# Spectral cross-attention followed by a top-two mixture-of-experts feed-forward layer

A Trainium2 kernel in raw Bass, and a series of changes to it. Each change is traced through the code, then its result is given.

The kernel normalises 2048 tokens and, for eight groups of two 128-token tiles, runs a Fourier transform (`dft`), projections (`project`) and an inverse transform (`inverse`) on the tensor engine, with a separate path for the Nyquist terms in banks 6 and 7. The scalar engine moves PSUM results to SBUF, the vector engine multiplies spectra and adds residuals, and the Pool engine forms `sums` in a ring of `SUMS = 3` slots. A gate then picks two of eight experts per token, and lists of rows are built so that each 256-row tile belongs to one expert. Pool gathers tile rows from `xn_dram` and scatters the results to `y_dram`, while tensor, scalar and vector engines run the expert layers in loops bounded by `bounds`. Every engine has its own program, and counting semaphores alone order them.

## The inputs

The reference program's inputs, by name, type and shape:

~~~text
x: float32 [32, 64, 128]
ctx_1024: float32 [32, 64, 128]
L0_xattn_Wq: float32 [128, 128]
L0_xattn_bq: float32 [128]
L0_xattn_Wk: float32 [128, 128]
L0_xattn_bk: float32 [128]
L0_xattn_Wv: float32 [128, 128]
L0_xattn_bv: float32 [128]
L0_ffn_gate_w: float32 [128, 8]
L0_ffn_gate_b: float32 [8]
L0_ffn_w1: float32 [8, 128, 1024]
L0_ffn_b1: float32 [8, 1024]
L0_ffn_w2: float32 [8, 512, 128]
L0_ffn_b2: float32 [8, 128]
~~~

## The kernel

This version passes the check below. Parts that the changes do not touch are left out, as marked.

~~~python
from contextlib import ExitStack
import numpy as np
import concourse.bass as bass
from concourse import mybir
F32 = mybir.dt.float32
F32R = mybir.dt.float32r
BF16 = mybir.dt.bfloat16
I32 = mybir.dt.int32
ALU = mybir.AluOpType
ACT = mybir.ActivationFunctionType
AX = mybir.AxisListType.X
P = 128
BATCH, SEQ, D = 32, 64, 128
TOK = BATCH * SEQ
NT = TOK // P
G = NT // 2
SLOTS = SEQ // 2
E = 8
FF = 512
FC = FF // P
CH = 2
XT = 256
MAX_TILES = (CH * TOK - E) // XT + E
HALVES = XT // P
AHEAD = 3
NCOL = HALVES * (MAX_TILES + AHEAD)
HOT_STARTS = (0, NT // 4, NT // 2, NT - NT // 4, NT - NT // 8)
HOT_PARTS = tuple(zip(HOT_STARTS, HOT_STARTS[1:] + (NT,)))
QUAD = D // 4
SUMS = 3
TURNS = (range(0, 4), range(4, 8), range(8, 12), range(12, 14), range(14, NT))
NEG = -3.0e38
LN_EPS = 1e-5
BACK = ((0, 3), (3, 8), (8, 13), (13, NT))
LOGISTIC_R, LOGISTIC_N = 3.9, 10
NYQ_SCALE = float(np.exp(3j * 1.5 * np.arctan(np.log(SLOTS + 1e-10))).real) / SEQ
BF16_ONE = 0x3F80
_W = [("ident", 128), ("fwd", 2 * 128), ("alt", 2 * 2), ("wave", 1), ("dc", 3 * 128),
# ... lines 39 to 44 left out
NCONST = _at
NFIRST = COL["inv"][0]
FROM_RE = {(0, 0, 0): (0, 1), (0, 0, 1): (2, 1), (1, 0, 0): (2, -1), (1, 0, 1): (0, 1),
           (0, 1, 0): (1, 1), (0, 1, 1): (3, 1), (1, 1, 0): (3, 1), (1, 1, 1): (1, -1)}
FROM_IM = {(0, 0, 0): (1, -1), (0, 0, 1): (3, -1), (1, 0, 0): (3, -1), (1, 0, 1): (1, 1),
           (0, 1, 0): (0, 1), (0, 1, 1): (2, 1), (1, 1, 0): (2, -1), (1, 1, 1): (0, 1)}
def constants():
# ... lines 52 to 56 left out
    def put(name, v):
        c[:, COL[name][0]:COL[name][1]] = np.asarray(v, np.float64).reshape(P, -1)
# ... lines 59 to 83 left out
    put("wave", np.tile(1.0 + 0.1 * wave, 2))
# ... lines 85 to 87 left out
    put("iota", np.tile(np.arange(P), (P, 1)))
    put("pcol", np.arange(P)[:, None] + P * np.arange(CH)[None, :])
    put("rev", np.tile(E - np.arange(E), (P, 1)))
    put("steps", np.tile(XT * np.arange(E), (P, 1)))
# ... lines 92 to 105 left out
class Steps:
    def __init__(self, eng, sem):
        self.eng, self.sem, self.n, self.base = eng, sem, 0, 0
    def done(self, ins):
        ins.then_inc(self.sem, 1)
        self.n += 1
    def settle(self):
        self.eng.wait_ge(self.sem, self.base + self.n)
    def enter(self, at, per_body):
        self.start, self.per_body = self.n, per_body
        self.base, self.n = self.start + at * per_body, 0
    def leave(self, times):
        assert self.n == self.per_body, (self.n, self.per_body)
        self.base, self.n = 0, self.start + times * self.per_body
def build(nc, x, ctx_in, wq, bq, wk, bk, wv, bv, gate_w, gate_b, w1, b1, w2, b2, cst, nyq, out, mem_scale):
    xn_dram = nc.dram_tensor("xn_rows", [TOK, D], F32, kind="Internal").ap()
    y_rows = CH * TOK + P * NCOL
    y_dram = nc.dram_tensor("y_rows", [y_rows, D], F32, kind="Internal").ap()
    tiles = lambda ap: ap.rearrange("(t p) d -> p t d", p=P)
    x_t, ctx_t, out_t, xn_t = tiles(x), tiles(ctx_in), tiles(out), tiles(xn_dram)
    with ExitStack() as ctx:
        def sb(name, shape, dt=F32):
            return ctx.enter_context(nc.sbuf_tensor(name, shape, dt))
        def sem(name):
            return ctx.enter_context(nc.semaphore(name))
# ... lines 131 to 180 left out
        logit2 = sb("logit2", [P, NT, E])
        rt = sums[:].rearrange("p a b -> p (a b)")[:, 0:6 * NT * E].rearrange("p (n t e) -> p n t e", n=6, e=E)
        hot = sb("hot", [P, CH, NT, E])
        chosen = sb("chosen", [P, E, NT])
# ... lines 185 to 190 left out
        ones_b = sb("ones_b", [P, P], BF16)
        bounds = sb("bounds", [P, E], I32)
        slot = sb("slot", [P, CH * NT])
        slot_i = sb("slot_i", [P, 3, CH * NT], I32)
        slot_f = sb("slot_f", [P, 2, CH * NT], BF16)
        iota_b = sb("iota_b", [P, P], BF16)
        hot_lo = shared_a[:].bitcast(BF16).rearrange("p (n q) -> p n q", q=P)
        hot_hi = basis[:].rearrange("p s m d -> p (s m d)")[:, 0:CH * NT * NCOL // 2].bitcast(BF16).rearrange(
            "p (n c) -> p n c", c=NCOL)
        hot_val = shared_b[:].bitcast(BF16).rearrange("p (n a c) -> p n a c", a=2, c=NCOL)
        by_choice = lambda ap: ap.rearrange("p (j t) a c -> p j t a c", j=CH)
        row = sb("row", [P, 6, NCOL])
        lists_all = sb("lists_all", [P, MAX_TILES + 2 * AHEAD, 2, HALVES], I32)
        taken, taken_a = sb("taken", [1, 2]), sb("taken_a", [1, 1])
        lists_now = sb("lists_now", [P, 2, 2, HALVES], I32)
        xg, y_sb = spec[:, 0], spec[:, 1]
        xT_hi = sb("xT_hi", [P, XT], F32R)
        xT_lo = sb("xT_lo", [P, XT], F32R)
        act, silu = prod1, prod2[:, 0]
        x_now = sb("x_now", [P, HALVES, D])
        y_in = xq[:].rearrange("p j t d -> p (j t) d").rearrange("p (t j) d -> p t j d", j=CH)
        x1T = res = ctx_sb
        x1T_bank = lambda t: t // 4 if t < NT - 2 else 0
        bank = ctx.enter_context(nc.psum_tensor("bank", [P, 8, 512], F32))
        def C(name, rows=P):
            return const[0:rows, COL[name][0]:COL[name][1]]
        def mat_steps(half, m2):
            h = half[:].rearrange("p (i q) (r c d) -> p i q r c d", i=2, r=2, d=QUAD)
            m = m2[:].rearrange("p i r (c d) -> p i (r c) d", d=QUAD)
            return ((m[:, 0, 0:2], h[:, 0, 0, 0], h[:, 0, 1, 1], ALU.subtract),
                    (m[:, 0, 2:4], h[:, 0, 0, 1, ::-1], h[:, 0, 1, 0, ::-1], ALU.add),
                    (m[:, 1, 2:4], h[:, 1, 0, 1], h[:, 1, 1, 0], ALU.add),
                    (m[:, 1, 0], h[:, 1, 0, 0, 1], h[:, 1, 1, 1, 1], ALU.subtract),
                    (m[:, 1, 1], h[:, 1, 1, 1, 0], h[:, 1, 0, 0, 0], ALU.subtract))
        def sum_steps(m2, s):
            n0, n1 = (m2[:, i].rearrange("p r (c d) -> p (r c) d", d=QUAD) for i in range(2))
            at = s.rearrange("p (n d) -> p n d", d=QUAD)
            pairs = lambda n: n.rearrange("p (r c) d -> p r c d", r=2)
            add = s[:, 0:6 * QUAD].rearrange("p (r c d) -> p r c d", r=2, d=QUAD)[:, :, 0:3:2]
            return ((add, pairs(n0), pairs(n1), ALU.add),
                    (at[:, 6:9:2], n1[:, 0:2], n0[:, 0:2], ALU.subtract),
                    (at[:, 1:8:6][:, ::-1], n0[:, 2:4], n1[:, 2:4], ALU.subtract))
# ... lines 233 to 235 left out
        w1_in = [sem(f"w1_in{i}") for i in range(4)]
        ident_ready, bias_split, warm_ready, w1_first_hi = (sem(n) for n in ("ident_ready", "bias_split", "warm_ready", "w1_first_hi"))
        w2_in, nyq_in, padded, nyq_split, casts_ready = (sem(n) for n in ("w2_in", "nyq_in", "padded", "nyq_split", "casts_ready"))
        w_turned, basis_ready, parts_ready, bias_ready, b1_turned, b1_ready = (
            sem(n) for n in ("w_turned", "basis_ready", "parts_ready", "bias_ready", "b1_turned", "b1_ready"))
        v_step, p_step, a_step = sem("v_step"), sem("p_step"), sem("a_step")
        var_ready, sd_ready, norm_ready, exp_ready, scale_ready = (
            sem(n) for n in ("var_ready", "sd_ready", "norm_ready", "exp_ready", "scale_ready"))
        q_ready, nyq_dft, nyq_spec, nyq_proj, nyq_q, nyq_sums = (
            sem(n) for n in ("q_ready", "nyq_dft", "nyq_spec", "nyq_proj", "nyq_q", "nyq_sums"))
        q_basis_ready, last_sums = sem("q_basis_ready"), sem("last_sums")
        dft_done, spec_ready, qk_done, v_done, prod1_ready, half1_ready, prod2_ready, half2_ready, sums_ready, att_done, x1_ready = (
            sem(n) for n in ("dft_done", "spec_ready", "qk_done", "v_done", "prod1_ready", "half1_ready", "prod2_ready",
                             "half2_ready", "sums_ready", "att_done", "x1_ready"))
        var2_ready, sd2_ready, scale2_ready, xn_ready, xn_out, x1_turned, x1T_ready, gate_done = (
            sem(n) for n in ("var2_ready", "sd2_ready", "scale2_ready", "xn_ready", "xn_out", "x1_turned",
                             "x1T_ready", "gate_done"))
        gap_ready, gap_exp, rowsum_ready, counted, bounds_ready, hot_hi_ready, hot_p_ready, hot_c_ready, hots_ready, listed, rows_ready = (
            sem(n) for n in ("gap_ready", "gap_exp", "rowsum_ready", "counted", "bounds_ready", "hot_hi_ready", "hot_p_ready", "hot_c_ready", "hots_ready",
                             "listed", "rows_ready"))
        gathered = [[sem(f"gathered{par}{h}") for h in range(HALVES)] for par in range(2)]
        scattered = [[sem(f"scattered{par}{h}") for h in range(HALVES)] for par in range(2)]
        x_moved, xT_turned, xT_hi_ready, xT_ready, up_done, silu_ready, act_ready, down_done, y_ready = (
            sem(n) for n in ("x_moved", "xT_turned", "xT_hi_ready", "xT_ready", "up_done", "silu_ready", "act_ready", "down_done", "y_ready"))
        lists_taken = sem("lists_taken")
        y_in_s = [sem(f"y_in{c}") for c in range(4)]
        p_ready, second_ready, res_ready, out_done = (sem(n) for n in ("p_ready", "second_ready", "res_ready", "out_done"))
        block = ctx.enter_context(nc.Block())
        @block.sync
        def _(sp):
            for c in range(2):
                sp.dma_start(x_sb[:, 8 * c:8 * c + 8, :], x_t[:, 8 * c:8 * c + 8, :]).then_inc(x_in[c], 16)
            sp.dma_start(ctx_sb[:], ctx_t).then_inc(ctx_in_s, 16)
            sp.wait_ge(x_in[1], 16)
            sp.dma_start(w1_pair[0], w1[0:2].rearrange("e d h -> d e h")).then_inc(w1_in[0], 16)
            sp.dma_start(const[:, NFIRST:], cst[:, NFIRST:]).then_inc(rest_in, 16)
            sp.dma_start(nyq_inv, nyq).then_inc(nyq_in, 16)
            def load_w1(i):
                sp.dma_start(w1_pair[i], w1[2 * i:2 * i + 2].rearrange("e d h -> d e h")).then_inc(w1_in[i], 16)
            load_w1(1)
            sp.dma_start(b2_sb[:].rearrange("p e d -> p (e d)"),
                         b2.rearrange("e d -> (e d)").partition_broadcast(P)).then_inc(small_in, 16)
            sp.dma_start(w2_sb[:], w2.rearrange("e (c f) d -> f (e c) d", f=P)).then_inc(w2_in, 16)
            sp.wait_ge(x1_ready, G)
            load_w1(2)
            for c in range(4):
                sp.wait_ge(xn_ready, 4 * (c + 1))
                sp.dma_start(xn_t[:, 4 * c:4 * c + 4, :], q_sb[:, 4 * c:4 * c + 4, :]).then_inc(xn_out, 16)
            sp.wait_ge(xn_out, 64)
            load_w1(3)
            sp.wait_ge(bounds_ready, 1)
            last = sp.value_load(bounds[0:1, E - 1:E], min_val=E, max_val=MAX_TILES)
            for h in range(HALVES):
                sp.wait_ge(scattered[0][h], ((last + 1) // 2) * 16 + 16)
                sp.wait_ge(scattered[1][h], (last // 2) * 16 + 32)
            sp.wait_ge(w1_ready, E)
            y_back = y_dram[0:CH * TOK].rearrange("(p t j) d -> p t j d", t=NT, j=CH)
            for c, (first, end) in enumerate(BACK):
                sp.dma_start(y_in[:, first:end], y_back[:, first:end]).then_inc(y_in_s[c], 16)
            for c, (first, end) in enumerate(BACK):
                sp.wait_ge(res_ready, c + 1)
                sp.dma_start(out_t[:, first:end, :], res[:, first:end, :]).then_inc(out_done, 16)
            sp.wait_ge(out_done, 64)
        @block.scalar
        def _(a):
# ... lines 301 to 316 left out
            def to_basis(m, table):
                for (r, ri, c), (part, sign) in table.items():
                    at = r * 128 + ri * 64 + c * QUAD
                    nc.scalar.activation(basis[:, :, m, at:at + QUAD], turned[:, :, part * QUAD:(part + 1) * QUAD],
                                         ACT.Copy, scale=float(sign)).then_inc(basis_ready, 1)
            to_basis(0, FROM_RE)
            to_basis(1, FROM_IM)
            def high_part(e):
                if e % 2 == 0:
                    a.wait_ge(w1_in[e // 2], 16)
                nc.scalar.activation(w1_hi[:, e, :], w1_pair[e // 2][:, e % 2, :], ACT.Copy).then_inc(w1_hi_ready, 1)
            a.wait_ge(scale_ready, 1)
            def normalise(tiles):
                for t in tiles:
                    nc.scalar.activation(q_sb[:, t, :], x_sb[:, t, :], ACT.Identity,
                                         bias=tok[:, 10, t:t + 1], scale=tok[:, 9, t:t + 1]).then_inc(q_ready, 1)
            def keep_spectra(g, par):
                a.wait_ge(dft_done, g + 1)
                nc.scalar.activation(spec[:, par].rearrange("p s r n -> p (s r n)"), bank[:, par, :],
                                     ACT.Copy).then_inc(spec_ready, 1)
            def keep_q(g, par):
                a.wait_ge(qk_done, g + 1)
                nc.scalar.activation(q_basis[:, par, :], bank[:, 2 + par, 0:256], ACT.Copy).then_inc(q_basis_ready, 1)
# ... lines 340 to 345 left out
            keep_q(1, 1)
            a.wait_ge(nyq_dft, 1)
            nc.scalar.activation(spec_n[:], bank[:, 7, 0:2 * BATCH], ACT.Copy).then_inc(nyq_spec, 1)
            keep_spectra(2, 0)
            a.wait_ge(nyq_proj, 1)
            nc.scalar.activation(q_n[:], bank[0:BATCH, 6, 0:128], ACT.Copy).then_inc(nyq_q, 1)
            nc.scalar.activation(kv_n[:, 0], bank[0:BATCH, 6, 256:512], ACT.Copy).then_inc(nyq_q, 1)
            nc.scalar.activation(kv_n[:, 1], bank[0:BATCH, 7, 128:384], ACT.Copy).then_inc(nyq_q, 1)
            for g in range(2, G - 2):
                keep_q(g, g % 2)
# ... lines 356 to 359 left out
                if g == 3:
                    a.wait_ge(rest_in, 16)
                    for dst, name in ((tri_b, "tri"), (ones_b, "ones"), (iota_b, "iota")):
                        nc.scalar.activation(dst[:], C(name), ACT.Copy).then_inc(casts_ready, 1)
            keep_q(G - 2, 0)
            keep_spectra(G - 1, 1)
            keep_q(G - 1, 1)
            nc.scalar.activation(taken_a[:], C("pcol", 1)[:, 0:1], ACT.Sqrt)
            def keep_x1T(n, tiles):
                a.wait_ge(x1_turned, n)
                k = len(tiles)
                nc.scalar.activation(x1T[:, tiles[0]:tiles[0] + k, :].rearrange("p t n -> p (t n)"),
                                     bank[:, x1T_bank(tiles[0]), 0:k * P], ACT.Copy).then_inc(x1T_ready, 1)
# ... lines 373 to 382 left out
            for j in range(CH):
                n = slice(j * NT, (j + 1) * NT)
                a.wait_ge(hot_hi_ready, j + 1)
                nc.scalar.activation(hot_val[:, n, 0, :], hot_hi[:, n], ACT.Copy, scale=C("pcol")[:, j:j + 1]).then_inc(hot_p_ready, 1)
            for t in range(NT):
                nc.scalar.activation(by_choice(hot_val)[:, :, t, 1, :], hot_hi.rearrange("p (j t) c -> p j t c", j=CH)[:, :, t, :],
# ... lines 389 to 392 left out
            def keep_xT_hi(n):
                a.wait_ge(xT_turned, n + 1)
                nc.scalar.activation(xT_hi[:], bank[:, 4, 0:XT], ACT.Copy).then_inc(xT_hi_ready, 1)
            a.wait_ge(bounds_ready, 1)
            ends = [a.value_load(bounds[0:1, e:e + 1], min_val=e + 1, max_val=MAX_TILES) for e in range(E)]
            keep_xT_hi(0)
# ... lines 399 to 413 left out
        def _(v):
            st = Steps(v, v_step)
            def op(fn, *args, **kw):
                if st.n:
                    st.settle()
                st.done(fn(*args, **kw))
            tt, ts, stt, cp = nc.vector.tensor_tensor, nc.vector.tensor_scalar, nc.vector.scalar_tensor_tensor, nc.vector.tensor_copy
            def ln_moments(part):
                me, mo, ve, vo = (stats[:, part, j] for j in (1, 4, 2, 5))
                st.done(tt(tok[:, 0, part], me, mo, ALU.add))
                st.done(tt(tok[:, 1, part], me, mo, ALU.subtract))
                st.done(tt(tok[:, 2, part], ve, vo, ALU.add))
                st.settle()
                st.done(ts(tok[:, 0, part], tok[:, 0, part], 0.5, None, ALU.mult))
                st.done(tt(tok[:, 1, part], tok[:, 1, part], tok[:, 1, part], ALU.mult))
                op(stt, tok[:, 1, part], tok[:, 1, part], D / 4.0, tok[:, 2, part], ALU.mult, ALU.add)
                st.settle()
                st.done(ts(tok[:, 2, part], tok[:, 1, part], 1.0 / D, LN_EPS, ALU.mult, ALU.add))
                return ts(tok[:, 1, part], tok[:, 1, part], 1.0 / D, None, ALU.mult)
            def ln_rstd(part):
                st.done(nc.vector.reciprocal(tok[:, 4, part], tok[:, 3, part]))
                op(tt, tok[:, 5, part], tok[:, 4, part], tok[:, 4, part], ALU.mult)
                op(tt, tok[:, 5, part], tok[:, 5, part], tok[:, 2, part], ALU.mult)
                op(ts, tok[:, 5, part], tok[:, 5, part], -0.5, 1.5, ALU.mult, ALU.add)
                op(tt, tok[:, 4, part], tok[:, 4, part], tok[:, 5, part], ALU.mult)
# ... lines 439 to 474 left out
            def low_part(e):
                if e < 2:
                    v.wait_ge(w1_first_hi, e + 1)
                else:
                    v.wait_ge(w1_hi_ready, e - 1)
                tt(w1_lo[:, e, :], w1_pair[e // 2][:, e % 2, :], w1_hi[:, e, :].bitcast(F32), ALU.subtract).then_inc(w1_ready, 1)
# ... lines 481 to 487 left out
            def multiply(left, right, prod, rows=P):
                n = prod.shape[1]
                for j in range(2):
                    l = left[:, :, j * QUAD:(j + 1) * QUAD].unsqueeze(2).to_broadcast([rows, n, 4, QUAD])
                    r = right[:, 128 * j:128 * j + 128].rearrange("p (m c) -> p m c", c=QUAD).unsqueeze(
                        1).to_broadcast([rows, n, 4, QUAD])
                    o = prod[:, :, 128 * j:128 * j + 128].rearrange("p n (m c) -> p n m c", c=QUAD)
                    last = tt(o, l, r, ALU.mult)
                return last
            def combine(half, dst):
                h = half[:].rearrange("p (i q) n -> p i q n", i=2)
                st.done(tt(dst[:, :, 0, :], h[:, :, 0, 0:64], h[:, :, 1, 64:128], ALU.subtract))
                st.done(tt(dst[:, :, 1, :], h[:, :, 0, 64:128], h[:, :, 1, 0:64], ALU.add))
            def residual(g, par):
                v.wait_ge(att_done, g + 1)
                pair = bass.ds(2 * g, 2)
                tt(x1_sb[:, pair, :], x_sb[:, pair, :], bank[:, 6 + par, 0:256].rearrange("p (t d) -> p t d", t=2),
                   ALU.add).then_inc(x1_ready, 1)
            def residual_stats(g):
                v.wait_ge(x1_ready, g + 1)
                for j in range(2):
                    st.done(nc.vector.bn_stats(stats[:, bass.ds(2 * g + j, 1), :], x1_sb[:, bass.ds(2 * g + j, 1), :]))
            def add_halves(prod, half):
                st.done(tt(half[:], prod[:, :, 0:128], prod[:, :, 128:256], ALU.add))
# ... lines 512 to 534 left out
            def split_nyquist():
                v.wait_ge(nyq_sums, 4)
                st.done(ts(nyq_parts[0:BATCH], sums_n[:], NYQ_SCALE, None, ALU.mult))
                op(stt, nyq_rest[:], sums_n[:], NYQ_SCALE, nyq_parts[0:BATCH], ALU.mult, ALU.subtract)
                op(cp, nyq_mid[:], nyq_rest[:])
                st.settle()
                cp(nyq_parts[BATCH:2 * BATCH], nyq_mid[:]).then_inc(nyq_split, 1)
                tt(nyq_parts[2 * BATCH:3 * BATCH], nyq_rest[:], nyq_mid[:], ALU.subtract).then_inc(nyq_split, 1)
# ... lines 543 to 574 left out
            def choose(src, best, onehot):
                op(nc.vector.tensor_reduce, best, src, AX, ALU.max)
                op(tt, rt[:, 0], src, over_e(best), ALU.is_equal)
                op(tt, rt[:, 1], rt[:, 0], rev, ALU.mult)
                op(nc.vector.tensor_reduce, tok[:, 14, :], rt[:, 1], AX, ALU.max)
                op(tt, onehot, rev, over_e(tok[:, 14, :]), ALU.is_equal)
# ... lines 581 to 598 left out
            op(tt, ex[:, 3, :], ex[:, 2, :], ex[:, 1, :], ALU.subtract)
            cp(bounds[:], ex[:, 2, :]).then_inc(bounds_ready, 1)
            op(stt, ex[:, 4, :], ex[:, 3, :], float(XT), bank[:, 3, 0:E], ALU.mult, ALU.add)
            op(tt, slot_e[:], ranks[:], chosen[:], ALU.subtract)
# ... lines 603 to 614 left out
            st.settle()
            v.wait_ge(casts_ready, 3)
            for j in range(CH):
                n = slice(j * NT, (j + 1) * NT)
# ... lines 619 to 635 left out
            st.settle()
            ts(lists_all[:, 0:MAX_TILES + AHEAD, 0, :], by_tile(row[:, 4, :]), 0.0, None, ALU.max).then_inc(rows_ready, 1)
            op(ts, row[:, 5, :], row[:, 5, :], float(NT), -1.0, ALU.mult, ALU.add)
            op(tt, row[:, 5, :], row[:, 5, :], bank[:, 7, NCOL:2 * NCOL], ALU.add)
            op(stt, row[:, 2, :], row[:, 3, :], (CH * NT - 1.0 / P) / CH, row[:, 5, :], ALU.mult, ALU.add)
            st.settle()
            stt(lists_all[:, AHEAD:, 1, :], by_tile(row[:, 2, :]), float(CH), by_tile(row[:, 1, :]), ALU.mult, ALU.add).then_inc(rows_ready, 1)
            def keep_xT(n):
                v.wait_ge(xT_hi_ready, n + 1)
                tt(xT_lo[:], bank[:, 4, 0:XT], xT_hi[:].bitcast(F32), ALU.subtract).then_inc(xT_ready, 1)
            def move_x(n):
                cp(x_now[:], xg[:, bass.ds(n % 2, 1)].rearrange("p o h d -> p (o h) d")).then_inc(x_moved, 1)
            def end_of(e):
                return v.value_load(bounds[0:1, e:e + 1], min_val=e + 1, max_val=MAX_TILES)
            v.wait_ge(bounds_ready, 1)
            ends = [end_of(0), end_of(1)]
            v.wait_ge(w1_ready, 2)
            for e in range(2, 4):
                low_part(e)
            for h in range(HALVES):
                v.wait_ge(gathered[0][h], 16)
            move_x(0)
            keep_xT(0)
            for h in range(HALVES):
                v.wait_ge(gathered[1][h], 16)
            move_x(1)
            ends.append(end_of(2))
            for e in range(E):
                with v.Fori(ends[e - 1] if e else 0, ends[e]) as t:
                    v.wait_ge(down_done, t + 1)
                    for c in range(FC):
# ... lines 667 to 670 left out
                    v.wait_ge(down_done, t + 2)
                    for h in range(HALVES):
                        v.wait_ge(scattered[0][h], (t // 2) * 16 + 16)
                        v.wait_ge(scattered[1][h], ((t + 1) // 2) * 16 + 16)
                    tt(y_sb[:, bass.ds(t % 2, 1)].rearrange("p o h d -> p (o h) d"), bank[:, 5:7, 0:D],
                       b2_sb[:, e:e + 1, :].to_broadcast([P, HALVES, D]), ALU.add).then_inc(y_ready, 1)
                    for h in range(HALVES):
                        v.wait_ge(gathered[0][h], (t // 2) * 16 + 32)
                        v.wait_ge(gathered[1][h], ((t + 1) // 2) * 16 + 16)
                    move_x(t + 2)
                if e < 4:
                    low_part(e + 4)
                if e + 3 < E:
                    ends.append(end_of(e + 3))
            v.wait_ge(gap_exp, 1)
            op(ts, tok[:, 5, :], tok[:, 13, :], 1.0, None, ALU.add)
            op(nc.vector.reciprocal, tok[:, 6, :], tok[:, 5, :])
            st.settle()
            tt(tok[:, 7, :], tok[:, 13, :], tok[:, 6, :], ALU.mult).then_inc(p_ready, 1)
            st.settle()
            for c, (first, end) in enumerate(BACK):
                v.wait_ge(y_in_s[c], 16)
                for t in range(first, end):
                    st.done(stt(res[:, t, :], y_in[:, t, 0, :], tok[:, 6, t:t + 1], x1_sb[:, t, :], ALU.mult, ALU.add))
                st.settle()
                v.wait_ge(second_ready, end)
                tt(res[:, first:end, :], res[:, first:end, :], y_in[:, first:end, 1, :], ALU.add).then_inc(res_ready, 1)
        @block.gpsimd
        def _(p):
            st = Steps(p, p_step)
            tt = nc.gpsimd.tensor_tensor
            p.wait_ge(bias_in, 48)
            copy = nc.gpsimd.tensor_copy
            def chain(fn, *args):
                if st.n:
                    st.settle()
                st.done(fn(*args))
# ... lines 708 to 712 left out
            def finish(g):
# ... lines 714 to 720 left out
                if g >= SUMS:
                    p.wait_ge(att_done, g - SUMS + 1)
                add, sub_re, sub_im = sum_steps(mat2, sums[:, at])
                st.done(tt(*add))
# ... lines 725 to 728 left out
            def product_n(left, right):
                for j in range(2):
                    l = left[:, :, j * QUAD:(j + 1) * QUAD].unsqueeze(2).to_broadcast([BATCH, 2, 4, QUAD])
                    r = right[:, 128 * j:128 * j + 128].rearrange("p (m c) -> p m c", c=QUAD).unsqueeze(
                        1).to_broadcast([BATCH, 2, 4, QUAD])
                    st.done(tt(prod_n[:, :, 128 * j:128 * j + 128].rearrange("p n (m c) -> p n m c", c=QUAD), l, r, ALU.mult))
                st.settle()
                st.done(tt(half_n[:], prod_n[:, :, 0:128], prod_n[:, :, 128:256], ALU.add))
                st.settle()
            def combine_n(dst):
                tt(dst[:, 0, :], half_n[:, 0, 0:64], half_n[:, 1, 64:128], ALU.subtract).then_inc(nyq_sums, 1)
                tt(dst[:, 1, :], half_n[:, 0, 64:128], half_n[:, 1, 0:64], ALU.add).then_inc(nyq_sums, 1)
            finish(0)
            p.wait_ge(nyq_q, 3)
            product_n(q_n[:].rearrange("p (n d) -> p n d", n=2), kv_n[:, 0])
            combine_n(mat_n)
            p.wait_ge(nyq_sums, 2)
            product_n(mat_n, kv_n[:, 1])
            combine_n(sums_n)
            for g in range(1, G - 1):
                finish(g)
            for n, (par, h) in enumerate((par, h) for par, h in ((0, 0), (0, 1), (1, 0), (1, 1), (1, 0), (1, 1))):
                at = CH * TOK + P * HALVES * MAX_TILES + 32 * n
                p.dma_start(y_dram[at:at + 32], const[0:32, 0:D]).then_inc(scattered[par][h], 16)
            p.wait_ge(bounds_ready, 1)
            last = p.value_load(bounds[0:1, E - 1:E], min_val=E, max_val=MAX_TILES)
            p.wait_ge(rows_ready, 1)
            def take_waits(cell):
                tt(taken[:, cell:cell + 1], C("pcol", 1)[:, 0:1], C("pcol", 1)[:, 0:1], ALU.add)
            def gather(par, offsets):
                for h in range(HALVES):
                    nc.gpsimd.indirect_dma_start(
                        out=xg[:, par, h, :], out_offset=None, in_=xn_dram,
                        in_offset=bass.IndirectOffsetOnAxis(ap=offsets[:, h:h + 1], axis=0)).then_inc(gathered[par][h], 16)
            def take_lists(t, par, pair):
                p.wait_ge(x_moved, t + 2)
                for h in range(HALVES):
                    p.wait_ge(scattered[par][h], 16 * pair + 16 * (1 + par))
                nc.gpsimd.tensor_copy(lists_now[:, par], lists_all[:, bass.ds(t + AHEAD, 1)].rearrange(
                    "p o k h -> p (o k) h")).then_inc(lists_taken, 1)
                p.wait_ge(lists_taken, t + 1)
            def scatter(t, par):
                p.wait_ge(y_ready, t + 2)
                take_waits(1)
                for h in range(HALVES):
                    nc.gpsimd.indirect_dma_start(
                        out=y_dram, out_offset=bass.IndirectOffsetOnAxis(ap=lists_now[:, par, 1, h:h + 1], axis=0),
                        in_=y_sb[:, par, h, :], in_offset=None).then_inc(scattered[par][h], 16)
            p.wait_ge(xn_out, 64)
            gather(0, lists_all[:, 0, 0])
            gather(1, lists_all[:, 1, 0])
            p.wait_ge(x_moved, 1)
            gather(0, lists_all[:, 2, 0])
            p.wait_ge(rows_ready, 2)
            with p.Fori(0, last // 2) as i:
                for par in range(2):
                    t = 2 * i + par
                    take_lists(t, par, i)
                    take_waits(0)
                    gather(1 - par, lists_now[:, par, 0])
                    scatter(t, par)
            with p.If(last % 2 == 1):
                take_lists(last - 1, 0, last // 2)
                scatter(last - 1, 0)
        @block.tensor
        def _(pe):
            pe.sem_inc(act_ready, FC)
            pe.sem_inc(down_done, 1)
            pe.sem_inc(y_ready, 1)
            mm, tr = nc.tensor.matmul, nc.tensor.transpose
            ident = C("ident")
            def keep_warm(times):
                for _ in range(times):
                    mm(bank[:, 0, 0:256], warm[:, 0:P], warm[:], start=True, stop=True)
            pe.wait_ge(warm_ready, 1)
            keep_warm(64)
            pe.wait_ge(const_in, 16)
            pe.wait_ge(w_in, 48)
            for i in range(3):
                last = tr(bank[:, 6, i * D:(i + 1) * D], w_raw[:, i, :], ident)
            last.then_inc(w_turned, 1)
            def nyquist(s, src, tiles):
                for t in tiles:
                    if s == 0:
                        pe.wait_ge(q_ready, t + 1)
                    last = mm(bank[:, 7, s * BATCH + 2 * t:s * BATCH + 2 * t + 2], src[:, t, :],
                              C("alt")[:, 2 * s:2 * s + 2], start=True, stop=True, skip_group_check=True)
                return last
            keep_warm(17)
            pe.wait_ge(ctx_in_s, 16)
            for t in range(NT):
                nyquist(1, ctx_sb, [t])
                keep_warm(1)
            pe.wait_ge(bias_split, 1)
            pe.wait_ge(ident_ready, 1)
            mm(bank[0:9, 5, 128:256], bias_part[:], ident_b[:], start=True, stop=True, skip_group_check=True).then_inc(parts_ready, 1)
            pe.wait_ge(b1_in, 16)
            tr(bank[:, 3, 0:E * 2 * FC], b1_rows[:], ident[0:E * 2 * FC, 0:E * 2 * FC]).then_inc(b1_turned, 1)
            def dft(g):
                if g >= 2:
                    pe.wait_ge(spec_ready, g - 1)
                y = bank[:, g % 2, :].rearrange("p (s r n) -> p s r n", s=2, r=2)
                for s, src in ((1, ctx_sb), (0, q_sb)):
                    if s == 0:
                        pe.wait_ge(q_ready, 2 * g + 2)
                    for j in range(2):
                        last = mm(y[:, s, :, 64 * j:64 * j + 64], src[:, 2 * g + j, :],
                                  C("fwd")[:, 128 * s:128 * s + 128].rearrange("p (r n) -> p r n", r=2), start=True, stop=True)
                last.then_inc(dft_done, 1)
            def project(g):
                if g >= 2:
                    pe.wait_ge(prod2_ready, g - 1)
                par = g % 2
                for i in range(3):
                    dst = bank[:, 2 + par, 256 * i:256 * i + 256] if i < 2 else bank[:, 4 + par, 0:256]
                    mm(dst, dc9[:, i, :], bbasis[:], start=True, stop=False, skip_group_check=True)
                    if i == 0:
                        pe.wait_ge(spec_ready, g + 1)
                    src = spec[:, par, min(i, 1)]
                    mm(dst, src[:, 0], basis[:, i, 0, :], start=False, stop=False, skip_group_check=True)
                    last = mm(dst, src[:, 1], basis[:, i, 1, :], start=False, stop=True, skip_group_check=True)
                    if i == 1:
                        last.then_inc(qk_done, 1)
                last.then_inc(v_done, 1)
            def inverse(g):
                if g < G - 1:
                    pe.wait_ge(sums_ready, g + 1)
                else:
                    pe.wait_ge(last_sums, 3)
                if g >= 2:
                    pe.wait_ge(x1_ready, g - 1)
                inv = C("inv").rearrange("p (j m n) -> p j m n", j=2, m=2)
                signs = nyq_inv.bitcast(BF16)
                for j in range(2):
                    at = bank[:, 6 + g % 2, 128 * j:128 * j + 128]
                    mm(at, inv[:, j, 0], sums[:, g % SUMS, 0:4 * QUAD], start=True, stop=False, skip_group_check=True)
                    mm(at, inv[:, j, 1], sums[:, g % SUMS, 5 * QUAD:9 * QUAD], start=False, stop=False, skip_group_check=True)
                    pe.wait_ge(nyq_split, 2)
                    last = mm(at.rearrange("p (q d) -> p q d", q=4), signs[:, (2 * g + j) * P:(2 * g + j + 1) * P],
                              nyq_parts[:].rearrange("p q (c d) -> p c q d", d=QUAD), start=False, stop=True, skip_group_check=True)
                last.then_inc(att_done, 1)
            def turn_x1(groups):
                for tiles in groups:
                    for t in tiles:
                        pe.wait_ge(x1_ready, t // 2 + 1)
                        at = (t - tiles[0]) * P
                        last = tr(bank[:, x1T_bank(t), at:at + P], x1_sb[:, t, :], ident)
                    last.then_inc(x1_turned, 1)
            def gate_sum():
                pe.wait_ge(prod2_ready, G - 1)
                pe.wait_ge(small_in, 48)
                mm(bank[:, 4, NT * E:(NT + 1) * E], C("ones"), gw_sb[:], start=True, stop=True).then_inc(gate_done, 1)
            def gate(groups):
                for tiles in groups:
                    pe.wait_ge(x1T_ready, TURNS.index(tiles) + 1)
                    for t in tiles:
                        mm(bank[:, 4, t * E:(t + 1) * E], x1T[:, t, :], gw_sb[:], start=True, stop=True).then_inc(gate_done, 1)
            dft(0)
            dft(1)
            pe.wait_ge(basis_ready, 16)
            pe.wait_ge(bias_ready, 9)
            project(0)
            nyquist(0, q_sb, range(0, 9))
            pe.wait_ge(b1_ready, 1)
            project(1)
            nyquist(0, q_sb, range(9, NT)).then_inc(nyq_dft, 1)
            dft(2)
            pe.wait_ge(nyq_spec, 1)
            for i in range(3):
                dst = bank[0:BATCH, 6, 256 * i:256 * i + 256] if i < 2 else bank[0:BATCH, 7, 128:384]
                n = 256 if i else 128
                last = mm(dst[:, 0:n], spec_n[:, min(i, 1), :], basis[:, i, 0, 0:n], start=True, stop=True)
            last.then_inc(nyq_proj, 1)
            pe.wait_ge(rest_in, 16)
            pe.wait_ge(nyq_in, 16)
            for g in range(1, G):
                if g + 1 < G:
                    project(g + 1)
                if g + 2 < G:
                    dft(g + 2)
                if g == 3:
                    pe.wait_ge(nyq_q, 3)
                    inverse(0)
                if g >= 3:
                    inverse(g - 2)
                if g == G - 1:
                    pe.wait_ge(prod1_ready, G - 1)
                    keep_warm(2)
                    turn_x1(TURNS[0:3])
                    gate_sum()
                    gate(TURNS[0:2])
                    inverse(G - 2)
            gate(TURNS[2:3])
            inverse(G - 1)
            pe.wait_ge(prod1_ready, G)
            turn_x1(TURNS[3:4])
            turn_x1(TURNS[4:5])
            gate(TURNS[3:5])
            pe.wait_ge(rowsum_ready, 1)
            pe.wait_ge(casts_ready, 3)
            mm(bank[:, 3, 0:E], tri_b[:], rowsum[:], start=True, stop=True)
            mm(bank[:, 3, E:2 * E], ones_b[:], rowsum[:], start=True, stop=True).then_inc(counted, 1)
            pe.wait_ge(bounds_ready, 1)
            ends = [pe.value_load(bounds[0:1, e:e + 1], min_val=e + 1, max_val=MAX_TILES) for e in range(E)]
            pe.wait_ge(hot_p_ready, CH)
            for t in range(NT):
                if t in HOT_STARTS:
                    pe.wait_ge(hots_ready, HOT_STARTS.index(t) + 1)
                pe.wait_ge(hot_c_ready, t + 1)
                for j in range(CH):
                    n = j * NT + t
                    last = mm(bank[:, 7, 0:2 * NCOL], hot_lo[:, n, :], hot_val[:, n].rearrange("p a c -> p (a c)"),
                              start=(n == 0), stop=(n == CH * NT - 1))
            last.then_inc(listed, 1)
            def turn_x():
                for h in range(HALVES):
                    last = tr(bank[:, 4, h * P:(h + 1) * P], x_now[:, h, :], ident)
                last.then_inc(xT_turned, 1)
            def heat(times):
                for _ in range(times):
                    mm(bank[:, 0, 0:256], ident, C("fwd"), start=True, stop=True)
            heat(6)
            pe.wait_ge(x_moved, 1)
            turn_x()
            heat(2)
            pe.wait_ge(w2_in, 16)
            for e in range(E):
                pe.wait_ge(w1_ready, e + 1)
                with pe.Fori(ends[e - 1] if e else 0, ends[e]) as t:
                    pe.wait_ge(xT_hi_ready, t + 1)
                    for c in range(FC):
# ... lines 960 to 968 left out
                        last.then_inc(up_done, 1)
                    pe.wait_ge(x_moved, t + 2)
                    turn_x()
                    pe.wait_ge(y_ready, t + 1)
                    for c in range(FC):
                        pe.wait_ge(act_ready, FC * t + FC + c + 1)
# ... lines 975 to 978 left out
_INS = ["x", "ctx_1024", "L0_xattn_Wq", "L0_xattn_bq", "L0_xattn_Wk", "L0_xattn_bk", "L0_xattn_Wv", "L0_xattn_bv",
        "L0_ffn_gate_w", "L0_ffn_gate_b", "L0_ffn_w1", "L0_ffn_b1", "L0_ffn_w2", "L0_ffn_b2"]
def kernel(**inputs):
# ... lines 982 to 985 left out
    for name in _INS:
# ... lines 987 to 990 left out
        args.append(nc.dram_tensor(f"in_{name}", arr.shape, mybir.dt.from_np(arr.dtype), kind="ExternalInput").ap())
    cst, nyq, mem_scale = constants()
    for name, arr in (("const_table", cst), ("const_nyquist", nyq)):
        arrays[name] = arr
        args.append(nc.dram_tensor(name, arr.shape, F32, kind="ExternalInput").ap())
    out = nc.dram_tensor("out_0", (TOK, D), F32, kind="ExternalOutput").ap()
# ... lines 997 to 1000 left out
~~~

## The check

Each version is built for the chip and then run in the instruction-level simulator with its race detector on. The run must end, and the outputs must be finite and agree with the reference within bounds. A version can fail by a data race (a PSUM bank conflict among them), a semaphore race, a deadlock, NaN or inf, wrong values, a read of memory that it has not written, or a refusal by the build. The simulator fills memory that was never written with NaN and refuses most reads of bytes that still belong to an earlier tile.

## Change 1, to the kernel above

This one passes the check and is taken as given; a later change starts from it.

~~~diff
--- before.py
+++ after.py
@@ -906,18 +906,17 @@
                     project(g + 1)
                 if g + 2 < G:
                     dft(g + 2)
-                if g == 3:
-                    pe.wait_ge(nyq_q, 3)
+                if g == 2:
+                    pe.wait_ge(nyq_sums, 2)
                     inverse(0)
-                if g >= 3:
-                    inverse(g - 2)
                 if g == G - 1:
                     pe.wait_ge(prod1_ready, G - 1)
                     keep_warm(2)
                     turn_x1(TURNS[0:3])
                     gate_sum()
                     gate(TURNS[0:2])
-                    inverse(G - 2)
+                if g >= 2:
+                    inverse(g - 1)
             gate(TURNS[2:3])
             inverse(G - 1)
             pe.wait_ge(prod1_ready, G)
@@ -925,7 +924,6 @@
             turn_x1(TURNS[4:5])
             gate(TURNS[3:5])
             pe.wait_ge(rowsum_ready, 1)
-            pe.wait_ge(casts_ready, 3)
             mm(bank[:, 3, 0:E], tri_b[:], rowsum[:], start=True, stop=True)
             mm(bank[:, 3, E:2 * E], ones_b[:], rowsum[:], start=True, stop=True).then_inc(counted, 1)
             pe.wait_ge(bounds_ready, 1)
~~~

## Change 2, to the kernel above

~~~diff
--- before.py
+++ after.py
@@ -201,8 +201,7 @@
         by_choice = lambda ap: ap.rearrange("p (j t) a c -> p j t a c", j=CH)
         row = sb("row", [P, 6, NCOL])
         lists_all = sb("lists_all", [P, MAX_TILES + 2 * AHEAD, 2, HALVES], I32)
-        taken, taken_a = sb("taken", [1, 2]), sb("taken_a", [1, 1])
-        lists_now = sb("lists_now", [P, 2, 2, HALVES], I32)
+        taken_a = sb("taken_a", [1, 1])
         xg, y_sb = spec[:, 0], spec[:, 1]
         xT_hi = sb("xT_hi", [P, XT], F32R)
         xT_lo = sb("xT_lo", [P, XT], F32R)
@@ -257,7 +256,6 @@
         scattered = [[sem(f"scattered{par}{h}") for h in range(HALVES)] for par in range(2)]
         x_moved, xT_turned, xT_hi_ready, xT_ready, up_done, silu_ready, act_ready, down_done, y_ready = (
             sem(n) for n in ("x_moved", "xT_turned", "xT_hi_ready", "xT_ready", "up_done", "silu_ready", "act_ready", "down_done", "y_ready"))
-        lists_taken = sem("lists_taken")
         y_in_s = [sem(f"y_in{c}") for c in range(4)]
         p_ready, second_ready, res_ready, out_done = (sem(n) for n in ("p_ready", "second_ready", "res_ready", "out_done"))
         block = ctx.enter_context(nc.Block())
@@ -682,6 +680,8 @@
                     low_part(e + 4)
                 if e + 3 < E:
                     ends.append(end_of(e + 3))
+            v.sem_inc(x_moved, MAX_TILES)
+            v.sem_inc(y_ready, MAX_TILES)
             v.wait_ge(gap_exp, 1)
             op(ts, tok[:, 5, :], tok[:, 13, :], 1.0, None, ALU.add)
             op(nc.vector.reciprocal, tok[:, 6, :], tok[:, 5, :])
@@ -750,46 +750,38 @@
             for n, (par, h) in enumerate((par, h) for par, h in ((0, 0), (0, 1), (1, 0), (1, 1), (1, 0), (1, 1))):
                 at = CH * TOK + P * HALVES * MAX_TILES + 32 * n
                 p.dma_start(y_dram[at:at + 32], const[0:32, 0:D]).then_inc(scattered[par][h], 16)
-            p.wait_ge(bounds_ready, 1)
-            last = p.value_load(bounds[0:1, E - 1:E], min_val=E, max_val=MAX_TILES)
             p.wait_ge(rows_ready, 1)
-            def take_waits(cell):
-                tt(taken[:, cell:cell + 1], C("pcol", 1)[:, 0:1], C("pcol", 1)[:, 0:1], ALU.add)
-            def gather(par, offsets):
+            def gather(t):
+                par = t % 2
+                if t >= 2:
+                    p.wait_ge(x_moved, t - 1)
                 for h in range(HALVES):
+                    if t >= 2:
+                        p.wait_ge(gathered[par][h], t // 2 * 16)
                     nc.gpsimd.indirect_dma_start(
                         out=xg[:, par, h, :], out_offset=None, in_=xn_dram,
-                        in_offset=bass.IndirectOffsetOnAxis(ap=offsets[:, h:h + 1], axis=0)).then_inc(gathered[par][h], 16)
-            def take_lists(t, par, pair):
-                p.wait_ge(x_moved, t + 2)
+                        in_offset=bass.IndirectOffsetOnAxis(ap=lists_all[:, t, 0, h:h + 1], axis=0)).then_inc(gathered[par][h], 16)
+            def scatter(t):
+                par = t % 2
+                p.wait_ge(y_ready, t + 2)
                 for h in range(HALVES):
-                    p.wait_ge(scattered[par][h], 16 * pair + 16 * (1 + par))
-                nc.gpsimd.tensor_copy(lists_now[:, par], lists_all[:, bass.ds(t + AHEAD, 1)].rearrange(
-                    "p o k h -> p (o k) h")).then_inc(lists_taken, 1)
-                p.wait_ge(lists_taken, t + 1)
-            def scatter(t, par):
-                p.wait_ge(y_ready, t + 2)
-                take_waits(1)
-                for h in range(HALVES):
+                    p.wait_ge(scattered[par][h], t // 2 * 16 + 16 * (1 + par))
                     nc.gpsimd.indirect_dma_start(
-                        out=y_dram, out_offset=bass.IndirectOffsetOnAxis(ap=lists_now[:, par, 1, h:h + 1], axis=0),
+                        out=y_dram, out_offset=bass.IndirectOffsetOnAxis(ap=lists_all[:, t + AHEAD, 1, h:h + 1], axis=0),
                         in_=y_sb[:, par, h, :], in_offset=None).then_inc(scattered[par][h], 16)
             p.wait_ge(xn_out, 64)
-            gather(0, lists_all[:, 0, 0])
-            gather(1, lists_all[:, 1, 0])
-            p.wait_ge(x_moved, 1)
-            gather(0, lists_all[:, 2, 0])
+            for t in range(AHEAD):
+                gather(t)
             p.wait_ge(rows_ready, 2)
-            with p.Fori(0, last // 2) as i:
-                for par in range(2):
-                    t = 2 * i + par
-                    take_lists(t, par, i)
-                    take_waits(0)
-                    gather(1 - par, lists_now[:, par, 0])
-                    scatter(t, par)
-            with p.If(last % 2 == 1):
-                take_lists(last - 1, 0, last // 2)
-                scatter(last - 1, 0)
+            for t in range(MAX_TILES):
+                if t + AHEAD < MAX_TILES + 2:
+                    gather(t + AHEAD)
+                scatter(t)
+            for par in range(2):
+                tiles_of = (MAX_TILES + 1 - par) // 2
+                for h in range(HALVES):
+                    p.wait_ge(scattered[par][h], tiles_of * 16 + 16 * (1 + par))
+                    p.wait_ge(gathered[par][h], (MAX_TILES + 3 - par) // 2 * 16)
         @block.tensor
         def _(pe):
             pe.sem_inc(act_ready, FC)
~~~

The runtime-bounded gather and scatter loop becomes an unrolled one over MAX_TILES reading lists_all directly, and the vector engine releases the unused tiles by adding MAX_TILES to x_moved and y_ready. Two things are to be checked: whether those sem_inc calls take effect only after the last move_x and y_sb increments have landed, and whether unused tiles scatter only to y_dram rows that y_back excludes.

Each tile's `tt(y_sb[:, ...` carries `.then_inc(y_ready, 1)`, and `pe.sem_inc(y_ready, 1)` adds one at the start, so after `last` tiles the count is last + 1. Between the final such write and `v.sem_inc(y_ready, MAX_TILES)` stand the `gathered` waits, `move_x` and the add to `x_moved`. The gather awaited there, for tile last + 1, is issued by Pool before `scatter(last - 1)` and says nothing about that write.

The Trainium skill's page "PSUM — Partial Sum Buffer" says a sequencer instruction waits only for earlier instructions to be dispatched, not completed. The add of 23 can therefore land while the final `y_sb` write is in flight. `scatter(last - 1)` waits for `y_ready` >= last + 1, which either update meets, so its DMA may read unfinished rows on a chip too. `x_moved` has the same flaw, but its ambiguous wait, last + 2, belongs to `gather(last + AHEAD)`, behind that scatter.

`y_back` takes rows 0 to 4095, with P * NCOL = 6656 rows behind them. The first unused scatter comes after `scatter(last - 1)`, so the semaphore race on `y_ready` is met first.

Verdict: it fails with a semaphore race.

Result: the version failed with a semaphore race.

~~~text
SemaphoreRace: DVE (I-1687) increments semaphore 192:y_ready from 22 to 45 and is not ordered after Pool (I-2256)'s wait for it >= 22, which can be met by DVE (I-1658) (incremented it to 22) and also by this update: on hardware the wait may pass after either.
~~~

## Change 3, on top of change 1

~~~diff
--- before.py
+++ after.py
@@ -201,8 +201,7 @@
         by_choice = lambda ap: ap.rearrange("p (j t) a c -> p j t a c", j=CH)
         row = sb("row", [P, 6, NCOL])
         lists_all = sb("lists_all", [P, MAX_TILES + 2 * AHEAD, 2, HALVES], I32)
-        taken, taken_a = sb("taken", [1, 2]), sb("taken_a", [1, 1])
-        lists_now = sb("lists_now", [P, 2, 2, HALVES], I32)
+        taken_a = sb("taken_a", [1, 1])
         xg, y_sb = spec[:, 0], spec[:, 1]
         xT_hi = sb("xT_hi", [P, XT], F32R)
         xT_lo = sb("xT_lo", [P, XT], F32R)
@@ -257,7 +256,6 @@
         scattered = [[sem(f"scattered{par}{h}") for h in range(HALVES)] for par in range(2)]
         x_moved, xT_turned, xT_hi_ready, xT_ready, up_done, silu_ready, act_ready, down_done, y_ready = (
             sem(n) for n in ("x_moved", "xT_turned", "xT_hi_ready", "xT_ready", "up_done", "silu_ready", "act_ready", "down_done", "y_ready"))
-        lists_taken = sem("lists_taken")
         y_in_s = [sem(f"y_in{c}") for c in range(4)]
         p_ready, second_ready, res_ready, out_done = (sem(n) for n in ("p_ready", "second_ready", "res_ready", "out_done"))
         block = ctx.enter_context(nc.Block())
@@ -682,6 +680,10 @@
                     low_part(e + 4)
                 if e + 3 < E:
                     ends.append(end_of(e + 3))
+            v.wait_ge(x_moved, ends[E - 1] + 2)
+            v.sem_inc(x_moved, MAX_TILES)
+            v.wait_ge(y_ready, ends[E - 1] + 1)
+            v.sem_inc(y_ready, MAX_TILES)
             v.wait_ge(gap_exp, 1)
             op(ts, tok[:, 5, :], tok[:, 13, :], 1.0, None, ALU.add)
             op(nc.vector.reciprocal, tok[:, 6, :], tok[:, 5, :])
@@ -750,46 +752,38 @@
             for n, (par, h) in enumerate((par, h) for par, h in ((0, 0), (0, 1), (1, 0), (1, 1), (1, 0), (1, 1))):
                 at = CH * TOK + P * HALVES * MAX_TILES + 32 * n
                 p.dma_start(y_dram[at:at + 32], const[0:32, 0:D]).then_inc(scattered[par][h], 16)
-            p.wait_ge(bounds_ready, 1)
-            last = p.value_load(bounds[0:1, E - 1:E], min_val=E, max_val=MAX_TILES)
             p.wait_ge(rows_ready, 1)
-            def take_waits(cell):
-                tt(taken[:, cell:cell + 1], C("pcol", 1)[:, 0:1], C("pcol", 1)[:, 0:1], ALU.add)
-            def gather(par, offsets):
+            def gather(t):
+                par = t % 2
+                if t >= 2:
+                    p.wait_ge(x_moved, t - 1)
                 for h in range(HALVES):
+                    if t >= 2:
+                        p.wait_ge(gathered[par][h], t // 2 * 16)
                     nc.gpsimd.indirect_dma_start(
                         out=xg[:, par, h, :], out_offset=None, in_=xn_dram,
-                        in_offset=bass.IndirectOffsetOnAxis(ap=offsets[:, h:h + 1], axis=0)).then_inc(gathered[par][h], 16)
-            def take_lists(t, par, pair):
-                p.wait_ge(x_moved, t + 2)
+                        in_offset=bass.IndirectOffsetOnAxis(ap=lists_all[:, t, 0, h:h + 1], axis=0)).then_inc(gathered[par][h], 16)
+            def scatter(t):
+                par = t % 2
+                p.wait_ge(y_ready, t + 2)
                 for h in range(HALVES):
-                    p.wait_ge(scattered[par][h], 16 * pair + 16 * (1 + par))
-                nc.gpsimd.tensor_copy(lists_now[:, par], lists_all[:, bass.ds(t + AHEAD, 1)].rearrange(
-                    "p o k h -> p (o k) h")).then_inc(lists_taken, 1)
-                p.wait_ge(lists_taken, t + 1)
-            def scatter(t, par):
-                p.wait_ge(y_ready, t + 2)
-                take_waits(1)
-                for h in range(HALVES):
+                    p.wait_ge(scattered[par][h], t // 2 * 16 + 16 * (1 + par))
                     nc.gpsimd.indirect_dma_start(
-                        out=y_dram, out_offset=bass.IndirectOffsetOnAxis(ap=lists_now[:, par, 1, h:h + 1], axis=0),
+                        out=y_dram, out_offset=bass.IndirectOffsetOnAxis(ap=lists_all[:, t + AHEAD, 1, h:h + 1], axis=0),
                         in_=y_sb[:, par, h, :], in_offset=None).then_inc(scattered[par][h], 16)
             p.wait_ge(xn_out, 64)
-            gather(0, lists_all[:, 0, 0])
-            gather(1, lists_all[:, 1, 0])
-            p.wait_ge(x_moved, 1)
-            gather(0, lists_all[:, 2, 0])
+            for t in range(AHEAD):
+                gather(t)
             p.wait_ge(rows_ready, 2)
-            with p.Fori(0, last // 2) as i:
-                for par in range(2):
-                    t = 2 * i + par
-                    take_lists(t, par, i)
-                    take_waits(0)
-                    gather(1 - par, lists_now[:, par, 0])
-                    scatter(t, par)
-            with p.If(last % 2 == 1):
-                take_lists(last - 1, 0, last // 2)
-                scatter(last - 1, 0)
+            for t in range(MAX_TILES):
+                if t + AHEAD < MAX_TILES + 2:
+                    gather(t + AHEAD)
+                scatter(t)
+            for par in range(2):
+                tiles_of = (MAX_TILES + 1 - par) // 2
+                for h in range(HALVES):
+                    p.wait_ge(scattered[par][h], tiles_of * 16 + 16 * (1 + par))
+                    p.wait_ge(gathered[par][h], (MAX_TILES + 3 - par) // 2 * 16)
         @block.tensor
         def _(pe):
             pe.sem_inc(act_ready, FC)
~~~

The gather and scatter loop is unrolled over MAX_TILES and reads lists_all directly, while the vector engine waits on x_moved and y_ready before adding MAX_TILES to each. Two things are to be checked: whether unused tiles scatter only to y_dram rows that y_back excludes, and whether ends[E - 1] + 2 and ends[E - 1] + 1 equal the counts of x_moved and y_ready after the last tile.

`scatter(t)` reads `lists_all[:, t + AHEAD, 1, h:h + 1]`, index 25 at most, and the write to `lists_all[:, AHEAD:, 1, :]` covers 26 tiles. An unused tile holds only slots without a token. Used tiles hold such slots too, since each tile serves one expert and is 256 rows long; one arithmetic over all 52 columns makes every entry. `y_back` takes 4096 rows, one per token and choice. Behind them `y_dram` has P * NCOL = 6656 rows, one per partition and column, and the priming writes begin at `P * HALVES * MAX_TILES`, past the 46 columns of the 23 tiles. The token-free slots of used tiles must go there already, since each row in front of them is the result of some token, and those of unused tiles follow the same arithmetic.

The `v.Fori` ranges join from 0 to `ends[E - 1]`. `x_moved` rises in `move_x(0)`, `move_x(1)` and once per trip, giving ends[E - 1] + 2. `y_ready` has one from `pe.sem_inc(y_ready, 1)` and one per trip, giving ends[E - 1] + 1. Both waits thus pass only after the last engine update. Pool's largest waits, 23 on `x_moved` and 24 on `y_ready`, are covered by these counts plus the added 23.

Verdict: it passes the check.

Result: the version passed the check.

## Change 4, on top of change 3

~~~diff
--- before.py
+++ after.py
@@ -855,8 +855,8 @@
                 signs = nyq_inv.bitcast(BF16)
                 for j in range(2):
                     at = bank[:, 6 + g % 2, 128 * j:128 * j + 128]
-                    mm(at, inv[:, j, 0], sums[:, g % SUMS, 0:4 * QUAD], start=True, stop=False, skip_group_check=True)
-                    mm(at, inv[:, j, 1], sums[:, g % SUMS, 5 * QUAD:9 * QUAD], start=False, stop=False, skip_group_check=True)
+                    mm(at, inv[:, j, 0], sums[:, g % 2, 0:4 * QUAD], start=True, stop=False, skip_group_check=True)
+                    mm(at, inv[:, j, 1], sums[:, g % 2, 5 * QUAD:9 * QUAD], start=False, stop=False, skip_group_check=True)
                     pe.wait_ge(nyq_split, 2)
                     last = mm(at.rearrange("p (q d) -> p q d", q=4), signs[:, (2 * g + j) * P:(2 * g + j + 1) * P],
                               nyq_parts[:].rearrange("p q (c d) -> p c q d", d=QUAD), start=False, stop=True, skip_group_check=True)
@@ -878,15 +878,18 @@
                     for t in tiles:
                         mm(bank[:, 4, t * E:(t + 1) * E], x1T[:, t, :], gw_sb[:], start=True, stop=True).then_inc(gate_done, 1)
             dft(0)
-            dft(1)
+            nyquist(1, ctx_sb, range(NT - 4, NT))
+            nyquist(0, q_sb, range(0, 4))
             pe.wait_ge(basis_ready, 16)
             pe.wait_ge(bias_ready, 9)
             project(0)
-            nyquist(0, q_sb, range(0, 9))
+            dft(1)
+            nyquist(0, q_sb, range(4, 8))
             pe.wait_ge(b1_ready, 1)
             project(1)
-            nyquist(0, q_sb, range(9, NT)).then_inc(nyq_dft, 1)
+            nyquist(0, q_sb, range(8, 12))
             dft(2)
+            nyquist(0, q_sb, range(12, NT)).then_inc(nyq_dft, 1)
             pe.wait_ge(nyq_spec, 1)
             for i in range(3):
                 dst = bank[0:BATCH, 6, 256 * i:256 * i + 256] if i < 2 else bank[0:BATCH, 7, 128:384]
@@ -900,17 +903,18 @@
                     project(g + 1)
                 if g + 2 < G:
                     dft(g + 2)
-                if g == 2:
-                    pe.wait_ge(nyq_sums, 2)
+                if g == 3:
+                    pe.wait_ge(nyq_q, 3)
                     inverse(0)
+                if g >= 3:
+                    inverse(g - 2)
                 if g == G - 1:
                     pe.wait_ge(prod1_ready, G - 1)
                     keep_warm(2)
                     turn_x1(TURNS[0:3])
                     gate_sum()
                     gate(TURNS[0:2])
-                if g >= 2:
-                    inverse(g - 1)
+                    inverse(G - 2)
             gate(TURNS[2:3])
             inverse(G - 1)
             pe.wait_ge(prod1_ready, G)
@@ -918,6 +922,7 @@
             turn_x1(TURNS[4:5])
             gate(TURNS[3:5])
             pe.wait_ge(rowsum_ready, 1)
+            pe.wait_ge(casts_ready, 3)
             mm(bank[:, 3, 0:E], tri_b[:], rowsum[:], start=True, stop=True)
             mm(bank[:, 3, E:2 * E], ones_b[:], rowsum[:], start=True, stop=True).then_inc(counted, 1)
             pe.wait_ge(bounds_ready, 1)
~~~

The inverse calls return to their later places with the nyq_q and casts_ready waits, inverse indexes sums by g % 2, and the nyquist calls are interleaved with dft and project, four ctx_sb tiles being repeated. Two things are to be checked: whether dft(1) behind project(0) leaves every wait satisfiable, and whether sums[:, g % 2] is the slot that finish(g) fills for each inverse(g).

`project(0)` waits for `spec_ready` 1, which follows `dft_done` 1 from `dft(0)` in front of it. `dft(1)` has g < 2, so it awaits no `spec_ready`, and its `q_ready` 4 was already awaited by `nyquist(0, q_sb, range(0, 4))`. `project(1)` needs `spec_ready` 2, fed by `dft(1)`, now ahead of it; `dft(2)` needs `spec_ready` 1. Each of these transform waits names work issued earlier, so moving `dft(1)` closes no circle.

`SUMS = 3`, and from g = 3 on `finish(g)` waits `att_done` g - 2, so it refills a slot once `inverse(g - 3)` has read it: group g lives in slot g % 3, as the removed lines read it. The index g % 2 agrees for g = 0 and 1. `inverse(2)` reads slot 0 instead of slot 2.

`finish(3)` writes slot 0, and its guard asks for `att_done` >= 1, which `inverse(0)` supplies; `inverse(2)` raises the count to 3. Pool's `st.done(tt(*add))` can overwrite `sums` while `inverse(2)` reads it: a data race. The wrong group is a second fault, but outputs are compared only after the race is caught.

Verdict: it fails with a data race.

Result: the version failed with a data race.

~~~text
RaceCondition: Single-core race (core 0)
WRITE(sums) without proper synchronization with prior op READ(sums) which is PE instruction #239, but this WRITE is only synchronized with PE instructions through #216.
Prior Instruction I-2609 :  PE Matmult out=[dt.float32@bank_set+3200:[[4096, 128], [1, 128]]] in=[dt.float32@sums_set:[[864, 128], [1, 128]], dt.float32@const_set+1029:[[1867, 128], [1, 128]]] start_tensor_calc=True stop_tensor_calc=False tile_size=(128, 128) tile_position=(0, 0) 
Current Instruction I-1812 :  PL TensorTensor wait:S[att_done]>=1 out=[dt.float32@sums_set:[[864, 128], [96, 2], [64, 2], [1, 32]]] in=[dt.float32@mat2_set:[[256, 128], [1, 128]], dt.float32@mat2_set+128:[[256, 128], [1, 128]]] op=AluOpType.add  update:S[p_step]++1
~~~

## Change 5, to the kernel above

~~~diff
--- before.py
+++ after.py
@@ -884,15 +884,18 @@
                     for t in tiles:
                         mm(bank[:, 4, t * E:(t + 1) * E], x1T[:, t, :], gw_sb[:], start=True, stop=True).then_inc(gate_done, 1)
             dft(0)
-            dft(1)
+            nyquist(1, ctx_sb, range(NT - 4, NT))
+            nyquist(0, q_sb, range(0, 4))
             pe.wait_ge(basis_ready, 16)
             pe.wait_ge(bias_ready, 9)
             project(0)
-            nyquist(0, q_sb, range(0, 9))
+            dft(1)
+            nyquist(0, q_sb, range(4, 8))
             pe.wait_ge(b1_ready, 1)
             project(1)
-            nyquist(0, q_sb, range(9, NT)).then_inc(nyq_dft, 1)
+            nyquist(0, q_sb, range(8, 12))
             dft(2)
+            nyquist(0, q_sb, range(12, NT)).then_inc(nyq_dft, 1)
             pe.wait_ge(nyq_spec, 1)
             for i in range(3):
                 dst = bank[0:BATCH, 6, 256 * i:256 * i + 256] if i < 2 else bank[0:BATCH, 7, 128:384]
~~~

The nyquist calls are split into groups of four among dft and project, dft(1) moves behind project(0), and the last four ctx_sb tiles are computed again. Two things are to be checked: whether the scalar engine can raise the spec_ready and q_ready counts awaited in the new order without a cycle, and whether every bank 7 column copied to spec_n holds its final value when nyq_dft rises.

The tensor engine now awaits `q_ready` 2 in `dft(0)`, 4 before `project(0)`, 8 before `project(1)`, 12 before `dft(2)` and 16 before `nyq_dft`; the removed order asked 2, 4, 9, 16 and 16 at those points. `spec_ready` 1 for `project(0)` comes from `dft(0)`, in front. `dft(1)` has g < 2 and awaits none; it feeds `spec_ready` 2, first awaited by `project(1)` behind it. `dft(2)` awaits 1. The scalar engine waits for `nyq_dft` before `keep_spectra(2, 0)`, but `spec_ready` 3 is needed only after `nyq_dft`. No circle forms.

`nyquist` writes columns s * BATCH + 2 * t and the next one. The early loop over all 16 ctx tiles fills 32 to 63; the four q groups fill 0 to 31. The repeat of tiles 12 to 15 rewrites 56 to 63 with `start=True`, which overwrites, so the values are unchanged.

The increment sits on the matmul of tile 15. The Trainium skill's page "TensorE: Matmul & The Clock Gate" says matmuls complete in program order, so all 64 columns are final when `spec_n` is copied.

Verdict: it passes the check.

Result: the version passed the check.

## Change 6, to the kernel above

~~~diff
--- before.py
+++ after.py
@@ -816,9 +816,9 @@
                 return last
             keep_warm(17)
             pe.wait_ge(ctx_in_s, 16)
-            for t in range(NT):
+            for t in range(0, NT - 4):
                 nyquist(1, ctx_sb, [t])
-                keep_warm(1)
+                keep_warm(2)
             pe.wait_ge(bias_split, 1)
             pe.wait_ge(ident_ready, 1)
             mm(bank[0:9, 5, 128:256], bias_part[:], ident_b[:], start=True, stop=True, skip_group_check=True).then_inc(parts_ready, 1)
@@ -861,8 +861,8 @@
                 signs = nyq_inv.bitcast(BF16)
                 for j in range(2):
                     at = bank[:, 6 + g % 2, 128 * j:128 * j + 128]
-                    mm(at, inv[:, j, 0], sums[:, g % SUMS, 0:4 * QUAD], start=True, stop=False, skip_group_check=True)
-                    mm(at, inv[:, j, 1], sums[:, g % SUMS, 5 * QUAD:9 * QUAD], start=False, stop=False, skip_group_check=True)
+                    mm(at, inv[:, j, 0], sums[:, g % 2, 0:4 * QUAD], start=True, stop=False, skip_group_check=True)
+                    mm(at, inv[:, j, 1], sums[:, g % 2, 5 * QUAD:9 * QUAD], start=False, stop=False, skip_group_check=True)
                     pe.wait_ge(nyq_split, 2)
                     last = mm(at.rearrange("p (q d) -> p q d", q=4), signs[:, (2 * g + j) * P:(2 * g + j + 1) * P],
                               nyq_parts[:].rearrange("p q (c d) -> p c q d", d=QUAD), start=False, stop=True, skip_group_check=True)
~~~

The early nyquist loop over ctx_sb stops four tiles short with two keep_warm repeats per tile, and inverse indexes sums by g % 2 instead of g % SUMS. Two things are to be checked: whether all the bank 7 columns that spec_n copies are written by this kernel before nyq_dft rises, and whether sums[:, g % 2] is the slot that holds group g's sums when inverse(g) reads it.

`nyquist` writes two columns of bank 7 per tile, from s * BATCH + 2 * t. With `range(0, NT - 4)` the ctx pass covers t = 0 to 11, columns 32 to 55. The q passes, `range(0, 9)` and `range(9, NT)`, cover columns 0 to 31. The doubled `keep_warm` goes to bank 0, and the other tensor-engine work ahead of `nyq_dft` targets banks 0 to 6. Columns 56 to 63, the last eight batches of ctx, receive no matmul.

The scalar engine waits for `nyq_dft` and copies `bank[:, 7, 0:2 * BATCH]`, all 64 columns, into `spec_n`. Eight of them were never written, so this copy reads uninitialised PSUM. On a chip it would pick up whatever the bank held and corrupt the Nyquist spectra.

For the second place, g % 2 equals g % SUMS for g = 0 and 1, but `inverse(2)` reads slot 0 where the three-slot ring keeps group 2 in slot 2. That second fault comes later: `inverse(0)` stands behind `nyq_q` 3, which follows `nyq_proj`, which follows the `nyq_spec` that the faulty copy raises.

Verdict: it reads memory that it has not written, or goes out of bounds.

Result: the version read memory that it had not written, or went out of bounds.

~~~text
RuntimeError: Attempt to read data for psum tensor bank (id: 1) accessed memory that's partially uninitialized
~~~
